# A change to a kernel

A Trainium2 kernel in raw Bass. Each change is traced through the code before it is run; then its result is given, and at the end why.

## The inputs

From the reference program:

~~~python
kernel_name = 'mk_recurrent_d1_jaxref_r8_f6d5a3'
~~~

The reference program's inputs, by name, type and shape:

~~~text
L0_attn_x: float32 [4, 256, 512]
L0_attn_codes_attn: int32 [4, 512, 512]
L0_attn_scales_attn: float32 [4, 512, 8]
L0_attn_codes_gu: int32 [2, 1792, 512]
L0_attn_scales_gu: float32 [2, 1792, 8]
L0_attn_codes_down: int32 [512, 1792]
L0_attn_scales_down: float32 [512, 28]
L0_attn_lora_A_h: float32 [6, 16, 512]
L0_attn_lora_A_down: float32 [16, 1792]
L0_attn_lora_B_attn: float32 [4, 512, 16]
L0_attn_lora_B_gu: float32 [2, 1792, 16]
L0_attn_lora_B_down: float32 [512, 16]
L0_ffn_w1: float32 [1792, 512]
L0_ffn_mean_w1: float32 [1792, 512]
L0_ffn_w2: float32 [512, 1792]
L0_ffn_mean_w2: float32 [512, 1792]
L0_ffn_w3: float32 [1792, 512]
L0_ffn_mean_w3: float32 [1792, 512]
~~~

## The kernel

This version passes the check below. Parts that the changes do not touch are left out, as marked.

~~~python
import concourse.bass as bass
from concourse import mybir
from contextlib import ExitStack
P = 128
TOKENS, HID, INTER, RANK = 1024, 512, 1792, 16
BLOCK = 64
EPS = 1e-5
CHUNKS = INTER // P
HC = HID // P
TT = TOKENS // P
HALF = TOKENS // 2
TRIO = 3 * HID
GATE, UP, DOWN = 0, 1, 2
HI, LO = 0, 1
PASSES = [(HI, HI), (HI, LO), (LO, HI)]
FIRST = 4
UNITS = 3 * FIRST
SCAN_TILES = 5
SCAN_W, SCAN_MEAN = 5, 3
SIGN_SLOTS = 4
POOL_SCAN = []
DVE_SUMS = [3, 4, 6, 8, 9, 11, 13, 14]
SUMS = SCAN_TILES + FIRST
GROUPS = [(0, 1, 2), (3, 4, 5), (6, 7, 8), (9, 10, 11), (12, 13),
          (14, 15), (16, 17, 18), (19, 20, 21), (22, 23, 24), (25, 26, 27)]
LAST = len(GROUPS) - 1
FFN_GROUPS = 5
H_SLOTS = 4
DN_SLOTS = 6
Y_SLOTS = 4
ROWS3 = 96
B0 = CHUNKS
NF4_STEP = 0.30380725860595703
NF4_START = -3.5571088790893555
NF4_RAMPS = [
    (-0.14346742630004883, 2.0353081226348877, 1.8810608386993408),
    (-0.04986381530761719, 0.6367983818054199, 0.5173912048339844),
    (-0.01675271987915039, 0.19196128845214844, 0.11900568008422852),
    (-0.008541107177734375, 0.08733153343200684, 0.03021693229675293),
    (-0.0056018829345703125, 0.048647403717041016, 0.009434223175048828),
]
UNIT_STEP = 0.3038071095943451
UNIT_START = -11.7084379196167
UNIT_RAMPS = [
    (-0.4722309112548828, 6.699328422546387, 6.191615104675293),
    (-0.16413021087646484, 2.096066474914551, 1.7030296325683594),
    (-0.05514240264892578, 0.6318511962890625, 0.39171504974365234),
    (-0.02811431884765625, 0.2874641418457031, 0.09946346282958984),
    (-0.018438339233398438, 0.16012096405029297, 0.031052589416503906),
]
RAMPS = len(NF4_RAMPS)
STAGES = ["D0", 4, 5, 6, "D1", 7, 8, 9, "D2", 10, 11, 12, "D3", 13, "X", "D4", "T", 14, 15, 16, "D5", 17, 18, 19, "D6",
          20, 21, 22, "D7", 23, 24, 25, "D8", 26, 27, "D9"]
BEFORE = dict(zip(STAGES[1:], STAGES))
SPLIT_IN = {"D0": 4, 4: 5, 5: 6, "D1": 7, 7: 8, 8: 9, "D2": 10, 10: 11, 11: 12, "D3": 13, "D4": 14, 14: 15, 15: 16,
            "D5": 17, 17: 18, 18: 19, "D6": 20, 20: 21, 21: 22, "D7": 23, 23: 24, 24: 25, "D8": 26, 26: 27}
ATTN_COUNT = {"D0": (0, 3), 4: (0, 3), 5: (0, 2), 6: (0, 4), "D1": (0, 4), 7: (0, 3), 8: (0, 3), 9: (0, 5),
              "D2": (0, 4), 10: (0, 3), 11: (0, 3), 12: (0, 4), "D3": (0, 7), 13: (3, 0)}
NF4_COUNT = {"X": (5, 0), "D4": (0, 4), "T": (0, 1), 14: (0, 3), 15: (2, 2), 16: (0, 4), "D5": (0, 3), 17: (1, 3),
             18: (2, 2), 19: (0, 4), "D6": (0, 5), 20: (0, 3), 21: (1, 3), 22: (0, 4), "D7": (0, 5), 23: (0, 3),
             24: (0, 4), 25: (0, 4), "D8": (0, 2)}
def ranges(counts):
    found, at = {}, 0
    for stage in STAGES:
        first, after = counts.get(stage, (0, 0))
        found[stage] = (range(at, at + first), range(at + first, at + first + after))
# ... lines 67 to 76 stand in the diff
    if SPLIT_IN.get(stage, 0) >= B0:
        ahead = BEFORE[stage]
        if ahead == "T":
            LORA_SIDE["D4", 6] = SPLIT_IN[stage]
        else:
            LORA_SIDE[ahead, 7 if ahead == "X" else 3 if type(ahead) is int else 6] = SPLIT_IN[stage]
def scan_on_pool(k):
    return k in POOL_SCAN
def pool_tiles(k):
    return sum(t <= k for t in POOL_SCAN)
def dve_tiles(k):
    return k + 1 - pool_tiles(k)
def dve_sums(k):
    return sum(t <= k for t in DVE_SUMS)
def act_sums(k):
    return k + 1 - dve_sums(k)
def gu_count(k, kind=UP):
    if k < FIRST:
        return FIRST * kind + k + 1
    return 2 * FIRST + k - FIRST + 1
def half_count(k, th):
    return 2 * k + th + 1
def block_kernel(nc, x, xT_in, w_in, mean_in, codes_in, scales_in, codes_attn, scale_qkv_in, scale_o_in,
                 A_qkv_in, B_qkv_in, A_o_in, B_o_in, A_gu_in, B_gu_in, A_down_in, B_down_in, out, sign_kept):
    f32, f32r = mybir.dt.float32, mybir.dt.float32r
    i8, u8 = mybir.dt.int8, mybir.dt.uint8
    ALU, ACT, AX = mybir.AluOpType, mybir.ActivationFunctionType, mybir.AxisListType
    x_v = x.rearrange("b s h -> (b s) h").rearrange("(t p) h -> p t h", p=P)
    xT_v = xT_in.rearrange("(q p) t -> p q t", p=P)
    out_v = out.rearrange("(q p) t -> p q t", p=P)
    ctx = ExitStack()
    with ctx:
        def sb(name, shape, dt=f32):
            return ctx.enter_context(nc.sbuf_tensor(name, shape, dt))
        def sem(name):
            return ctx.enter_context(nc.semaphore(name))
        ramp_bias = sb("ramp_bias", [P, 2, RAMPS])
        abs_sums = sb("abs_sums", [P, 3 * SUMS])
        abs_part = sb("abs_part", [P, 3])
        coeff = sb("coeff", [P, 3])
        scale_qkv = sb("scale_qkv", [P, 4, 3, 8])
        xT = sb("xT", [P, 2, HC, TOKENS], f32r)
        with nc.sbuf_tensor("xn", [P, TT, HID], f32) as xn:
            pass
        y = sb("y", [P, HC, TOKENS])
        with nc.sbuf_tensor("silu_gate", [P, H_SLOTS, 2, TOKENS], f32) as silu_gate:
            pass
        with nc.sbuf_tensor("A_down_raw", [P, 2 * TOKENS], f32) as A_down_raw:
            pass
        with nc.sbuf_tensor("h_slots01", [P, 2, 2, TOKENS], f32), \
                nc.sbuf_tensor("B_gu_raw", [P, 2 * TOKENS], f32) as B_gu_raw, \
                nc.sbuf_tensor("A_gu", [P, 2, HC, ROWS3], f32r) as A_gu, \
                nc.sbuf_tensor("A_gu_raw", [P, HC, ROWS3], f32) as A_gu_raw, \
                nc.sbuf_tensor("B_down_raw", [P, HID], f32) as B_down_raw:
            pass
        h = sb("h", [P, H_SLOTS, 2, TOKENS], f32r)
        gu = sb("gu", [P, 2, 2, 2, HID], f32r)
        with nc.sbuf_tensor("dn_units", [P, FIRST, 2, HID], f32), \
                nc.sbuf_tensor("junk", [P, HID], f32) as junk, \
                nc.sbuf_tensor("ident", [P, P], f32) as ident, \
                nc.sbuf_tensor("ones", [P, P], f32) as ones, \
                nc.sbuf_tensor("stats", [P, TT, 6], f32) as stats, \
                nc.sbuf_tensor("moments", [P, TT, 2], f32) as moments, \
                nc.sbuf_tensor("ln", [P, 5, TT], f32) as ln, \
                nc.sbuf_tensor("inv_std", [P, TT], f32) as inv_std, \
                nc.sbuf_tensor("scale_qkv_raw", [P, 4, 3, 8], f32) as scale_qkv_raw:
# ... lines 143 to 203 left out
        def weight32(k, first, end):
            return base[:, k % 2, first:end] if k < B0 else acc[k % 2][:, first:end]
# ... lines 206 to 331 left out
        def _(sp):
# ... lines 333 to 351 left out
            def load_ffn(k):
                if k == 4:
                    sp.wait_ge(gu_lo, 4)
                elif k > 5:
# ... lines 356 to 362 left out
            def load_attn(a):
# ... lines 364 to 366 left out
                elif a > 1:
# ... lines 368 to 376 left out
                        sp.dma_start(scale_o[64 * part:64 * part + 64, :],
                                     scale_o_in[mi, part:part + 1, :].to_broadcast([64, HID])
                                     ).then_inc(scale_o_loaded, 16)
            def load_codes(k):
                if k < B0 + 2:
                    sp.wait_ge(ffn_made, 3 * (B0 - FIRST))
                else:
                    sp.wait_ge(nf4_ramped, RAMPS * (k - 1 - B0))
                sp.dma_start(codes[:, k % 2, :], codes_in[k - B0].rearrange("p m n -> p (m n)")
                             ).then_inc(codes_loaded[k % 2], 16)
            def load_scale(k):
                if k == B0:
                    sp.wait_ge(dn_lo, B0)
                    sp.wait_ge(gu_lo, gu_count(B0 - 1))
                else:
                    sp.wait_ge(nf4_scaled, k - B0)
                for part in range(2):
                    sp.dma_start(scale[64 * part:64 * part + 64, :],
                                 scales_in[k - B0, part:part + 1, :].to_broadcast([64, TRIO])).then_inc(scale_loaded, 16)
            load_scan(0)
            load_scan(1)
            load_unit(0)
            load_scan(2)
            load_unit(1)
            load_scan(3)
            load_unit(2)
            load_scan(4)
            load_unit(3)
            for kind in (UP, DOWN):
                for n in range(SCAN_TILES):
                    load_scan(SCAN_TILES * kind + n)
                    if n > 0:
                        load_unit(FIRST * kind + n - 1)
            sp.dma_start(scale_qkv_raw[:, :, :, :], scale_qkv_in).then_inc(scales_loaded, 16)
            load_ffn(4)
            sum_wait(sp, 3 * SCAN_TILES - 1)
            sp.wait_ge(scan_sign, 3 * SCAN_TILES)
            for n, src in enumerate((A_qkv_in, B_qkv_in, A_o_in, B_o_in)):
                sp.dma_start(attn_raw[:, n, :], src).then_inc(attn_raw_loaded, 16)
            load_attn(0)
            load_ffn(5)
            load_attn(1)
            load_ffn(6)
            load_attn(2)
            load_ffn(7)
            load_ffn(8)
            load_attn(3)
            load_ffn(9)
            load_attn(4)
            load_ffn(10)
            load_attn(5)
            load_ffn(11)
            load_attn(6)
            load_ffn(12)
            sp.wait_ge(down_done, 3 * TT)
            sp.dma_start(A_down_raw[0:ROWS3, 0:INTER], A_down_in).then_inc(A_down_loaded, 16)
            load_attn(7)
            load_ffn(13)
            load_codes(B0)
            load_codes(B0 + 1)
            load_scale(B0)
            sp.wait_ge(down_done, 4 * TT)
            sp.dma_start(B_down_raw[0:ROWS3, :], B_down_in).then_inc(small_loaded, 16)
            sp.dma_start(A_gu_raw[:, :, :], A_gu_in).then_inc(small_loaded, 16)
            sp.dma_start(B_gu_raw[0:ROWS3, 0:INTER], B_gu_in[:, GATE, :]).then_inc(B_gu_loaded, 16)
# ... lines 442 to 452 stand in the diff
                    load_codes(k + 1)
            sp.wait_ge(nf4_added, RAMPS * CHUNKS)
            sp.wait_ge(dn_lo, 2 * CHUNKS - 1)
            sp.dma_start(x_again[:, :, :], xT_v).then_inc(x_again_loaded, 16)
            for t in range(TT):
                hq, sl = tile_slice(t)
                sp.wait_ge(out_ready, t + 1)
                sp.dma_start(out_v[:, hq, sl], y[:, hq, sl]).then_inc(out_stored, 16)
            sp.wait_ge(out_stored, 16 * TT)
        @block.gpsimd
        def _(pool):
            nc.gpsimd.memset(ident[:], 0.0).then_inc(const_ready, 1)
            nc.gpsimd.memset(ones[:], 1.0).then_inc(const_ready, 1)
            pool.wait_ge(const_ready, 2)
            nc.gpsimd.affine_select(out=ident[:], in_=ident[:], compare_op=ALU.not_equal, fill=1.0, base=0,
                                    pattern=[[-1, P]], channel_multiplier=1).then_inc(const_ready, 1)
            def attn_tables():
                sum_wait(pool, 3 * SCAN_TILES - 1)
                pool.wait_ge(scan_sign, 3 * SCAN_TILES)
                nc.gpsimd.memset(MT_acc[:, :, :], 0.0).then_inc(MT_zero, 1)
                pool.wait_ge(MT_zero, 1)
                nc.gpsimd.memset(B_qkv_lo[64:128, :].bitcast(f32), 0.0).then_inc(attn_table_lo, 1)
                pool.wait_ge(attn_table_lo, 1)
                for c in range(HC):
                    nc.gpsimd.tensor_copy(MT_acc[:, c, c * P:(c + 1) * P], ident[:]).then_inc(MT_zero, 1)
                pool.wait_ge(scales_loaded, 16)
                nc.gpsimd.tensor_scalar(scale_qkv[:, :, :, :].rearrange("p m w b -> p (m w b)"),
                                        scale_qkv_raw[:, :, :, :].rearrange("p m w b -> p (m w b)"),
                                        1.0 / 3.0, 0.0, ALU.mult, ALU.add).then_inc(scales_ready, 1)
                pool.wait_ge(attn_table_hi, 2)
                pool.wait_ge(MT_zero, 1 + HC)
                pool.wait_ge(scales_ready, 1)
                nc.gpsimd.tensor_tensor(A_qkv[64:128, :], attn_raw[64:128, 0, :], A_qkv[64:128, :].bitcast(f32),
                                        ALU.subtract).then_inc(attn_table_lo, 1)
                pool.wait_ge(attn_table_lo, 2)
                nc.gpsimd.tensor_tensor(B_qkv_lo[0:64, :], attn_raw[0:64, 1, :], B_qkv_hi[0:64, :].bitcast(f32),
                                        ALU.subtract).then_inc(attn_table_lo, 1)
                pool.wait_ge(attn_table_hi, 4)
                pool.wait_ge(attn_table_lo, 3)
                nc.gpsimd.tensor_tensor(A_o[32:64, :], attn_raw[32:64, 2, :], A_o[32:64, :].bitcast(f32),
                                        ALU.subtract).then_inc(attn_table_lo, 1)
                pool.wait_ge(attn_table_lo, 4)
                nc.gpsimd.tensor_tensor(B_o[64:96, :], attn_raw[64:96, 3, :], B_o[64:96, :].bitcast(f32),
                                        ALU.subtract).then_inc(attn_table_lo, 1)
                pool.wait_ge(attn_table_lo, 5)
            def unit_subtract(u):
                pool.wait_ge(unit_loaded[u], 32)
                nc.gpsimd.tensor_tensor(unit_raw(u), unit_raw(u), unit_base(u), ALU.subtract
                                        ).then_inc(unit_diff_pool, 1)
            def scan_subtract(k):
                scan_loaded(pool, k)
                nc.gpsimd.tensor_tensor(scan_w[:, k % SCAN_W, :], scan_w[:, k % SCAN_W, :], scan_mean[:, k % SCAN_MEAN, :],
                                        ALU.subtract).then_inc(scan_diff_pool, 1)
            def y_add(g):
                for t in range(TT):
                    q = TT * (g - 1) + t
                    hq, sl = tile_slice(t)
                    pool.wait_ge(y_out, TT * g + t + 1)
                    pool.dma_start((y if g < FFN_GROUPS else y2)[:, hq, sl], y_part[:, q % Y_SLOTS, :], accum_op=ALU.add
                                   ).then_inc(y_added[q % Y_SLOTS], 16)
            for kind in (UP, DOWN):
                for n in range(SCAN_TILES):
                    if scan_on_pool(SCAN_TILES * kind + n):
                        scan_subtract(SCAN_TILES * kind + n)
                    if n > 0:
# ... lines 518 to 537 left out
        def _(act):
# ... lines 539 to 584 left out
            def gu_high(k):
                if k < B0:
                    act.wait_ge(ffn_made, 3 * (k - FIRST) + 2)
                else:
                    act.wait_ge(nf4_scaled, k - B0 + 1)
                if k == 4:
                    act.wait_ge(up_done, half_count(1, 1))
                elif k == 5:
# ... lines 593 to 597 left out
            def dn_high(k):
                if k < B0:
                    act.wait_ge(ffn_made, 3 * (k - FIRST) + 3)
                else:
                    act.wait_ge(side_used, SIDES + k - B0 + 1)
# ... lines 603 to 606 left out
                if k >= DN_SLOTS:
                    g = [k - DN_SLOTS in ks for ks in GROUPS].index(True)
                    act.wait_ge(down_done, TT * (g + 1))
                nc.scalar.activation(dn[:, k % DN_SLOTS, HI, :], weight32(k, 2 * HID, TRIO), ACT.Copy).then_inc(dn_hi, 1)
            def silu(k, th):
# ... lines 612 to 616 left out
                nc.scalar.activation(silu_buf(k, th), ps[:, :], ACT.Silu, scale=1.0 if k < B0 else UNIT_STEP
# ... lines 618 to 645 left out
            def attn_step(s):
                a, j = s // RAMPS, s % RAMPS
                slope, _, _ = NF4_RAMPS[j]
                if s < 8 * RAMPS:
                    if j == 0:
                        act.wait_ge(attn_loaded[a % 2], 16 * (a // 2) + 16)
                        if a < 2:
                            act.wait_ge(gu_lo, 7)
                        elif a % 2 == 0:
                            act.wait_ge(attn_scaled, a // 2)
                        else:
                            act.wait_ge(side_used, 6 * (a // 2 - 1) + 2)
                        nc.scalar.activation(attn_acc[:, a % 2, :, :], attn_codes[:, a % 2, :, :], ACT.Copy,
                                             bias=NF4_START, scale=NF4_STEP).then_inc(attn_start, 1)
                    if s < 2:
                        act.wait_ge(dn_lo, 1)
                    else:
                        act.wait_ge(attn_added, s - 1)
                    nc.scalar.activation(attn_ramp[:, s % 2, :, :], attn_codes[:, a % 2, :, :], ACT.Relu,
                                         bias=ramp_bias[:, 0, j:j + 1], scale=slope).then_inc(attn_ramped, 1)
                mi, at = (s - 14) // 10, (s - 14) % 10
                if at == 0 and 0 <= mi < 4:
                    act.wait_ge(side_used, 6 * mi + 1)
                    nc.scalar.activation(w_qkv[:, HI, :], w_qkv32[:, LO, :], ACT.Copy).then_inc(attn_hi, 1)
                    act.wait_ge(side_used, 6 * mi + 2)
                    nc.scalar.activation(w_o[:, HI, :], w_o32[:, LO, :], ACT.Copy).then_inc(attn_hi, 1)
            def nf4_step(s):
                n, j = s // RAMPS, s % RAMPS
                k = B0 + n
                slope, _, _ = UNIT_RAMPS[j]
                if j == 0:
                    act.wait_ge(codes_loaded[k % 2], 16 * (n // 2) + 16)
                if s < 2:
                    act.wait_ge(attn_added, 8 * RAMPS)
                    act.wait_ge(side_used, 6 * 3 + 2)
                else:
                    act.wait_ge(nf4_added, s - 1)
                nc.scalar.activation(ramp[:, s % 2, :], codes[:, k % 2, :], ACT.Relu,
                                     bias=ramp_bias[:, 1, j:j + 1], scale=slope).then_inc(nf4_ramped, 1)
            def steps(stage, part, first=0, end=None):
                for s in ATTN_STEPS[stage][part][first:end]:
                    attn_step(s)
                for s in NF4_STEPS[stage][part][first:end]:
                    nf4_step(s)
            def split(stage):
                if stage in SPLIT_IN:
                    gu_high(SPLIT_IN[stage])
                    dn_high(SPLIT_IN[stage])
            def phase(k):
                if BEFORE[k] == k - 1:
                    h_high(k - 1, 1)
                steps(k, 0)
                steps(k, 1, 0, 1)
                silu(k, 0)
                split(k)
                steps(k, 1, 1, 2)
                silu(k, 1)
                steps(k, 1, 2, 3)
                if k == B0 - 1:
                    MT_high()
                h_high(k, 0)
                steps(k, 1, 3)
            def down_stage(g):
                stage = f"D{g}"
                if type(BEFORE.get(stage, 3)) is int:
                    h_high(BEFORE.get(stage, 3), 1)
                steps(stage, 0)
                for t in range(TT):
# ... lines 714 to 721 stand in the diff
                    nc.scalar.activation(MT[:, HI, c, :], MT_acc[:, c, :], ACT.Copy).then_inc(MT_hi, 1)
            def A_down_high():
                act.wait_ge(A_down_loaded, 16)
                act.wait_ge(dn_lo, FIRST)
                nc.scalar.activation(A_down[0:ROWS3, :], A_down_raw[0:ROWS3, 0:INTER], ACT.Copy).then_inc(A_down_hi, 1)
            def small_high():
                act.wait_ge(small_loaded, 32)
                nc.scalar.activation(B_down_raw[0:ROWS3, :], B_down_raw[0:ROWS3, :], ACT.Copy, scale=1.0 / UNIT_STEP
                                     ).then_inc(small_scaled, 1)
                nc.scalar.activation(A_gu[:, HI, :, :], A_gu_raw[:, :, :], ACT.Copy).then_inc(small_hi, 1)
                act.wait_ge(small_scaled, 1)
                nc.scalar.activation(B_down[0:ROWS3, :], B_down_raw[0:ROWS3, :], ACT.Copy).then_inc(small_hi, 1)
            def B_gu_scale(kind):
                act.wait_ge(B_gu_loaded, 16 * kind + 16)
                nc.scalar.activation(B_gu_raw[0:ROWS3, 0:INTER], B_gu_raw[0:ROWS3, 0:INTER], ACT.Copy,
                                     scale=1.0 / UNIT_STEP).then_inc(B_gu_scaled, 1)
            def B_gu_high(kind):
                act.wait_ge(B_gu_scaled, kind + 1)
                if kind == 0:
                    act.wait_ge(side_done, SIDES)
                nc.scalar.activation(B_gu[0:ROWS3, kind, :], B_gu_raw[0:ROWS3, 0:INTER], ACT.Copy).then_inc(B_gu_hi, 1)
            scan_signs(0)
            for t in range(4):
                x_high(t)
            early_high()
            scan_signs(1)
            for t in range(4, TT):
                x_high(t)
            unit_sum(0)
            early_sign()
            scan_signs(2)
            unit_sum(1)
            scan_signs(3)
            unit_sum(2)
            unit_signs(1)
            unit_sum(3)
            scan_signs(4)
            unit_signs(2)
            unit_high(1)
            unit_signs(3)
            silu(0, 0)
            scan_signs(5)
            unit_high(2)
            silu(0, 1)
            silu(1, 0)
            unit_high(3)
            unit_sum(4)
            silu(1, 1)
            scan_signs(6)
            unit_sum(5)
            silu(2, 0)
            scan_signs(7)
            silu(2, 1)
            scan_signs(8)
            unit_sum(6)
            unit_signs(4)
            unit_sum(7)
            scan_signs(9)
            unit_signs(5)
            silu(3, 0)
            unit_signs(6)
            unit_signs(7)
            unit_high(4)
            silu(3, 1)
            unit_high(5)
            unit_high(6)
            unit_high(7)
            scan_signs(10)
            unit_sum(8)
            scan_signs(11)
            h_high(0, 0)
            scan_signs(12)
            h_high(0, 1)
            unit_sum(9)
            scan_signs(13)
            h_high(1, 0)
            unit_sum(10)
            unit_sum(11)
            h_high(1, 1)
            for u in range(8, 12):
                unit_signs(u)
            scan_signs(14)
            h_high(2, 0)
            unit_high(8)
            unit_high(9)
            h_high(2, 1)
            unit_high(10)
            unit_high(11)
            h_high(3, 0)
            attn_table_high()
            for stage in STAGES[:-1]:
                if stage == "X":
                    h_high(13, 1)
                    steps("X", 0, 0, 2)
                    for t in range(TT):
                        hq, sl = tile_slice(t)
                        act.wait_ge(x1_done, HC if t < HC else TT)
                        nc.scalar.activation(xT[:, HI, hq, sl], x1_ps[t][:, :], ACT.Copy).then_inc(x1_hi, 1)
                        if t == 1:
                            small_high()
# ... lines 822 to 832 stand in the diff
                        A_down_high()
                    if stage == 13:
                        B_gu_scale(GATE)
                        B_gu_high(GATE)
                    if stage == 16:
                        for slot in range(Y_SLOTS):
                            act.wait_ge(y_added[slot], 16 * TT * (FFN_GROUPS - 1) // Y_SLOTS)
                        for hq in range(HC):
# ... lines 841 to 849 stand in the diff
            for which, ramps in enumerate((NF4_RAMPS, UNIT_RAMPS)):
                for j, (_, start, _) in enumerate(ramps):
                    nc.vector.memset(ramp_bias[:, which, j:j + 1], start)
            def scan_subtract(k):
                scan_loaded(dve, k)
                nc.vector.tensor_tensor(scan_w[:, k % SCAN_W, :], scan_w[:, k % SCAN_W, :], scan_mean[:, k % SCAN_MEAN, :],
                                        ALU.subtract).then_inc(scan_diff, 1)
            def scan_sum(k):
                kind, n = k // SCAN_TILES, k % SCAN_TILES
                diff_wait(dve, k)
                nc.vector.tensor_reduce(abs_sums[:, SUMS * kind + n:SUMS * kind + n + 1], scan_w[:, k % SCAN_W, :],
                                        axis=AX.X, op=ALU.add, apply_absolute_value=True).then_inc(scan_abs_dve, 1)
            def unit_subtract(u):
                dve.wait_ge(unit_loaded[u], 32)
                nc.vector.tensor_tensor(unit_raw(u), unit_raw(u), unit_base(u), ALU.subtract
                                        ).then_inc(unit_diff_dve, 1)
            for t in range(TT):
                dve.wait_ge(x_loaded[t // 2], 16)
                nc.vector.bn_stats(stats[:, t, :], xn[:, t, :]).then_inc(ln_step, 1)
            dve.wait_ge(ln_step, TT)
            for t in range(TT):
                last = nc.vector.bn_aggr(moments[:, t, :], stats[:, t, :])
            last.then_inc(xn_ready, 1)
            dve.wait_ge(xn_ready, 1)
            nc.vector.tensor_scalar(ln[:, 0, :], moments[:, :, 1], EPS, None, ALU.add).then_inc(ln_step, 1)
            scan_subtract(0)
            dve.wait_ge(root_done, 1)
            nc.vector.reciprocal(ln[:, 2, :], ln[:, 1, :]).then_inc(xn_ready, 1)
            dve.wait_ge(xn_ready, 2)
            nc.vector.tensor_tensor(ln[:, 2, :], ln[:, 2, :], ln[:, 0, :], ALU.mult).then_inc(xn_ready, 1)
            dve.wait_ge(xn_ready, 3)
            nc.vector.tensor_tensor(ln[:, 2, :], ln[:, 2, :], ln[:, 1, :], ALU.add).then_inc(xn_ready, 1)
            dve.wait_ge(xn_ready, 4)
            nc.vector.tensor_scalar(ln[:, 3, :], ln[:, 2, :], 0.5, None, ALU.mult).then_inc(xn_ready, 1)
            dve.wait_ge(xn_ready, 5)
            nc.vector.reciprocal(inv_std[:, :], ln[:, 3, :]).then_inc(xn_ready, 1)
            dve.wait_ge(xn_ready, 6)
            def normalise(t):
                nc.vector.tensor_scalar(xn[:, t, :], xn[:, t, :], moments[:, t, 0:1], inv_std[:, t:t + 1],
                                        ALU.subtract, ALU.mult).then_inc(xn_ready, 1)
            def x_low(t):
                dve.wait_ge(xT_hi, t + 1)
                nc.vector.tensor_tensor(xT[:, LO, :, t * P:(t + 1) * P],
                                        x_ps[t].rearrange("p (c t) -> p c t", c=HC),
                                        xT[:, HI, :, t * P:(t + 1) * P].bitcast(f32), ALU.subtract).then_inc(xT_lo, 1)
            def take_coeff(m):
                sum_wait(dve, SCAN_TILES * (m + 1) - 1)
                dve.wait_ge(unit_abs, FIRST * (m + 1))
                nc.vector.tensor_reduce(abs_part[:, m:m + 1], abs_sums[:, SUMS * m:SUMS * (m + 1)],
                                        axis=AX.X, op=ALU.add).then_inc(part_ready, 1)
                dve.wait_ge(total_ready, m + 1)
                nc.vector.tensor_scalar(coeff[:, m:m + 1], side_ps[:, m:m + 1], 1.0 / (INTER * HID), None, ALU.mult
                                        ).then_inc(coeff_ready, 1)
                dve.wait_ge(coeff_ready, m + 1)
            def unit_make(u):
                kind = u // FIRST
                dve.wait_ge(unit_sign, u + 1)
                nc.vector.scalar_tensor_tensor(unit_base(u), unit_raw(u), coeff[:, kind:kind + 1], unit_base(u),
                                               ALU.mult, ALU.add).then_inc(unit_made, 1)
            def unit_low(u):
                if u < 2 * FIRST:
                    dve.wait_ge(gu_hi, u + 1)
                else:
                    dve.wait_ge(dn_hi, u - 2 * FIRST + 1)
                nc.vector.tensor_tensor(unit_split(u)[:, LO, :], unit_base(u), unit_split(u)[:, HI, :].bitcast(f32),
                                        ALU.subtract).then_inc(gu_lo if u < 2 * FIRST else dn_lo, 1)
            def ffn_make(k):
                dve.wait_ge(base_loaded[k % 2], 16 * ((k - FIRST) // 2) + 16)
                dve.wait_ge(sign_loaded[k % 2], 16 * ((k - FIRST) // 2) + 16)
                for kind in (GATE, UP, DOWN):
# ... lines 920 to 930 left out
            def lora_add(k):
                dve.wait_ge(nf4_scaled, k - B0 + 1)
                dve.wait_ge(side_done, SIDES + k - B0 + 1)
                nc.vector.tensor_tensor(weight32(k, 2 * HID, TRIO), weight32(k, 2 * HID, TRIO), side_ps[:, :], ALU.add
                                        ).then_inc(side_used, 1)
            def h_make(k, th):
                dve.wait_ge(silu_done, half_count(k, th))
                dve.wait_ge(up_done, half_count(k, th))
                if k < B0:
# ... lines 940 to 1013 left out
            def nf4_step(s):
                n, j = s // RAMPS, s % RAMPS
                k = B0 + n
# ... lines 1017 to 1027 left out
            def steps(stage, part, first=0, end=None):
                for s in ATTN_STEPS[stage][part][first:end]:
                    attn_step(s)
                for s in NF4_STEPS[stage][part][first:end]:
                    nf4_step(s)
            def split(stage):
                if stage in SPLIT_IN:
                    if SPLIT_IN[stage] >= B0:
# ... lines 1036 to 1038 left out
            def make(stage):
                if SPLIT_IN.get(stage, B0) < B0:
                    ffn_make(SPLIT_IN[stage])
            def phase(k):
# ... lines 1043 to 1045 left out
                steps(k, 0)
                if BEFORE[k] == k - 1:
                    h_low(k - 1, 1)
                steps(k, 1, 0, 1)
                split(k)
                steps(k, 1, 1, 2)
                if k == B0 - 1:
                    MT_low(0)
                h_make(k, 0)
                if k == B0 - 1:
                    MT_low(1)
                steps(k, 1, 2, 3)
                h_low(k, 0)
                steps(k, 1, 3)
                if k == B0 - 1:
                    MT_low(2)
                    MT_low(3)
            def down_stage(g):
# ... lines 1064 to 1067 left out
                steps(stage, 0)
                if type(BEFORE.get(stage, 3)) is int:
                    h_low(BEFORE.get(stage, 3), 1)
                steps(stage, 1, 0, 1)
                split(stage)
                steps(stage, 1, 1)
# ... lines 1074 to 1087 left out
            def B_gu_low_rows(kind):
                dve.wait_ge(B_gu_hi, kind + 1)
                nc.vector.tensor_tensor(B_gu[64:96, kind, :], B_gu_raw[64:96, 0:INTER],
                                        B_gu[64:96, kind, :].bitcast(f32), ALU.subtract).then_inc(B_gu_lo, 1)
# ... lines 1092 to 1128 left out
            unit_low(2)
            unit_make(3)
            scan_subtract(6)
            unit_low(3)
            scan_sum(6)
            scan_subtract(7)
            scan_subtract(8)
            scan_sum(8)
            scan_subtract(9)
            scan_sum(9)
            take_coeff(UP)
            unit_make(4)
            unit_make(5)
            unit_low(4)
            unit_make(6)
            unit_low(5)
            unit_make(7)
            unit_low(6)
            scan_subtract(10)
            unit_low(7)
            scan_subtract(11)
            scan_sum(11)
            h_make(0, 0)
            scan_subtract(12)
            h_low(0, 0)
            h_make(0, 1)
            scan_subtract(13)
            h_low(0, 1)
            scan_sum(13)
            h_make(1, 0)
            scan_subtract(14)
            h_low(1, 0)
            scan_sum(14)
            h_make(1, 1)
            h_low(1, 1)
            take_coeff(DOWN)
            unit_make(8)
            unit_make(9)
            h_make(2, 0)
            unit_make(10)
            h_low(2, 0)
            unit_make(11)
            h_make(2, 1)
            unit_low(8)
            h_low(2, 1)
            unit_low(9)
            unit_low(10)
            h_make(3, 0)
            unit_low(11)
            h_low(3, 0)
            for stage in STAGES[:-1]:
                if stage == "X":
                    h_make(13, 1)
                    steps("X", 0, 0, 1)
                    h_low(13, 1)
                    steps("X", 0, 1, 2)
                    for t in range(TT):
                        hq, sl = tile_slice(t)
                        dve.wait_ge(x1_hi, t + 1)
                        nc.vector.tensor_tensor(xT[:, LO, hq, sl], x1_ps[t][:, :], xT[:, HI, hq, sl].bitcast(f32),
                                                ALU.subtract).then_inc(x1_lo, 1)
                        if t == 2:
                            small_low()
                        if t == 6:
                            B_gu_low_rows(GATE)
# ... lines 1194 to 1213 stand in the diff
                hq, sl = tile_slice(t)
                n = TT * LAST + t
                dve.wait_ge(down_done, n + 1)
                dve.wait_ge(z_ready, 2 * t + 2)
                nc.vector.scalar_tensor_tensor(y[:, hq, sl], down_ps[n % 3][:, :], UNIT_STEP, y[:, hq, sl],
                                               ALU.mult, ALU.mult).then_inc(gated, 1)
                dve.wait_ge(gated, t + 1)
                nc.vector.tensor_tensor(y[:, hq, sl], y[:, hq, sl], y2[:, hq, sl], ALU.add).then_inc(out_ready, 1)
        @block.tensor
        def _(pe):
            pe.wait_ge(const_ready, 3)
            for t in range(TT):
                pe.wait_ge(xn_ready, 6 + t + 1)
                for c in range(HC):
                    last = nc.tensor.matmul(x_ps[t][:, c * P:(c + 1) * P], xn[:, t, c * P:(c + 1) * P], ident[:],
                                            is_transpose=True, start=(c == 0), stop=(c == HC - 1))
                last.then_inc(xT_tr, 1)
            def early_mean(th):
                pe.wait_ge(gu_lo, 1)
                pe.wait_ge(xT_lo, TT // 2 * (th + 1))
                for hc in range(HC):
                    for w_part, x_part in PASSES:
                        nc.tensor.matmul(early_ps[th][:, :], gu_weight(0, GATE)[:, w_part, hc * P:(hc + 1) * P],
                                         xT[:, x_part, hc, th * HALF:(th + 1) * HALF],
                                         start=(hc == 0 and w_part == x_part == HI),
                                         stop=(hc == HC - 1 and w_part == LO))
            def early_signs(th):
                pe.wait_ge(unit_sign, 1)
                for hc in range(HC):
                    for x_part in (HI, LO):
                        last = nc.tensor.matmul(up_ps[th][:, :], sign_T[:, hc * P:(hc + 1) * P],
                                                xT[:, x_part, hc, th * HALF:(th + 1) * HALF],
                                                start=(hc == 0 and x_part == HI), stop=(hc == HC - 1 and x_part == LO))
                last.then_inc(gate_done, 1)
            def total(m):
                pe.wait_ge(part_ready, m + 1)
                nc.tensor.matmul(side_ps[:, m:m + 1], ones[:], abs_part[:, m:m + 1], start=True, stop=True
                                 ).then_inc(total_ready, 1)
            def project(k, kind, th):
                if kind == GATE or k < FIRST:
                    pe.wait_ge(gu_lo, gu_count(k, kind))
                if kind == GATE:
                    if k == FIRST:
                        pe.wait_ge(h_lo, half_count(k - 1, th))
                    elif k > 1:
                        pe.wait_ge(silu_done, half_count(k - 1, th))
                elif k == 0:
                    pe.wait_ge(early_part, th + 1)
                elif k == 1:
                    pe.wait_ge(silu_done, half_count(FIRST - 1, th))
                else:
                    pe.wait_ge(h_lo, half_count(k - 2 if k < FIRST else k - 1, th))
                ps = gate_ps[th] if kind == GATE else up_bank(k, th)
                w = gu_weight(k, kind)
                for hc in range(HC):
                    for w_part, x_part in PASSES:
                        last = nc.tensor.matmul(ps[:, :], w[:, w_part, hc * P:(hc + 1) * P],
                                                xT[:, x_part, hc, th * HALF:(th + 1) * HALF],
                                                start=(hc == 0 and w_part == x_part == HI),
                                                stop=(k < B0 and hc == HC - 1 and w_part == LO))
                if k >= B0:
                    pe.wait_ge(T_lo, th + 1)
                    pe.wait_ge(B_gu_lo, kind + 1)
                    c = k - B0
                    last = nc.tensor.matmul(ps[:, :], B_gu[0:ROWS3, kind, c * P:(c + 1) * P],
                                            T3[0:ROWS3, th * HALF:(th + 1) * HALF], start=False, stop=True)
                last.then_inc(gate_done if kind == GATE else up_done, 1)
            def down(g, t):
                th, hq = t // HC, t % HC
                n = TT * g + t
                ks = GROUPS[g]
# ... lines 1285 to 1292 left out
                elif n >= 3:
# ... lines 1294 to 1321 left out
            def lora_down(k):
                pe.wait_ge(side_used, SIDES + k - B0)
                if k == B0:
# ... lines 1325 to 1327 left out
                c = k - B0
                nc.tensor.matmul(side_ps[:, :], A_down[0:ROWS3, c * P:(c + 1) * P], B_down[0:ROWS3, :],
                                 start=True, stop=True).then_inc(side_done, 1)
            def aside(stage, slot):
                for n, place in enumerate(ATTN_SIDE):
                    if place == (stage, slot):
                        if n % 6 == 0:
                            lora_qkv(n // 6)
                        elif n % 6 == 1:
# ... lines 1337 to 1341 left out
            def phase(k):
# ... lines 1343 to 1346 left out
                project(k, UP, 0)
                aside(k, 2)
                project(k, UP, 1)
# ... lines 1350 to 1388 left out
            for c in range(1, FIRST):
                project(c, GATE, 0)
                if c == FIRST - 1:
                    total(UP)
                project(c, GATE, 1)
            for c in range(FIRST):
                project(c, UP, 0)
                project(c, UP, 1)
                if c == 2:
                    total(DOWN)
            for stage in STAGES:
                if stage == "X":
                    x1_stage()
                elif stage == "T":
                    rank_stage()
                elif type(stage) is int:
# ... lines 1405 to 1407 left out
def kernel(**inputs):
# ... lines 1409 to 1415 left out
    def down_tiles(w):
        return w.T.reshape(CHUNKS, P, HID)
# ... lines 1418 to 1434 left out
    B_gu3 = [rows_at([(32 * s + 16 * m, B_gu[m].T) for s in range(3)], INTER)[0:ROWS3] for m in range(2)]
    arrays = {
        "x": x,
        "xT": x.reshape(TOKENS, HID).T,
# ... lines 1439 to 1441 left out
        "scales": np.concatenate([project_scales(scales_gu[0]), project_scales(scales_gu[1]),
                                  get("attn_scales_down").T.reshape(CHUNKS, 2, HID)], 2),
        "codes_attn": np.stack([codes_attn[0], codes_attn[1], codes_attn[2], codes_attn[3].T], 1
                               ).reshape(HC, P, 4, HID).astype(np.uint8),
        "scale_qkv": scales_attn[0:3].reshape(3, HC, P, 8).transpose(2, 1, 0, 3),
        "scale_o": scales_attn[3].T.reshape(HC, 2, HID),
# ... lines 1448 to 1450 left out
        "B_o": rows_at([(32 * s, B_attn[3].T) for s in range(3)], HID),
# ... lines 1452 to 1454 left out
        "B_down": rows_at([(32 * s, B_down.T) for s in range(3)], HID)[0:ROWS3],
# ... lines 1456 to 1464 left out
    return np.ascontiguousarray(result.results[0]["out"].T).reshape(x.shape)
~~~

## The check

Each version is built for the chip and then run in the instruction-level simulator with its race detector on. The run must end, and the outputs must be finite and agree with the reference within bounds. A version can fail by a data race, a semaphore race, a deadlock, NaN or inf, wrong values, a read of memory that it has not written, or a refusal by the build. The simulator fills memory that was never written with NaN and refuses most reads of bytes that still belong to an earlier tile.

## Change 1, to the kernel above

~~~diff
--- before.py
+++ after.py
@@ -67,10 +67,10 @@
         at += first + after
     return found
 ATTN_STEPS, NF4_STEPS = ranges(ATTN_COUNT), ranges(NF4_COUNT)
-ATTN_SIDE = [(4, 3), ("D1", 0), (7, 0), (7, 2), (7, 3), (8, 0),
-             (8, 2), (8, 3), (9, 3), ("D2", 2), ("D2", 4), ("D2", 6),
-             ("D2", 7), (10, 0), (11, 2), (12, 0), (12, 2), (12, 3),
-             ("D3", 0), ("D3", 2), ("D3", 6), ("D3", 7), (13, 0), (13, 1)]
+ATTN_SIDE = [(4, 3), ("D1", 0), (7, 0), (7, 2), (7, 3), (8, 1),
+             (8, 2), (8, 3), ("D2", 1), ("D2", 3), ("D2", 5), ("D2", 7),
+             (10, 0), (10, 1), (11, 3), (12, 1), (12, 2), ("D3", 0),
+             ("D3", 1), ("D3", 3), ("D3", 6), ("D3", 7), (13, 0), (13, 1)]
 SIDES = len(ATTN_SIDE)
 LORA_SIDE = {}
 for stage in STAGES:
@@ -442,11 +442,11 @@
             sp.wait_ge(x1_lo, TT)
             sp.wait_ge(MT_lo, HC)
             sp.dma_start(y2[:, :, :], xT[:, HI, :, :].bitcast(f32)).then_inc(y2_copied, 16)
-            load_scale(B0 + 1)
-            load_codes(B0 + 2)
             sp.wait_ge(B_gu_hi, 1)
             sp.wait_ge(B_gu_lo, 1)
             sp.dma_start(B_gu_raw[0:ROWS3, 0:INTER], B_gu_in[:, UP, :]).then_inc(B_gu_loaded, 16)
+            load_scale(B0 + 1)
+            load_codes(B0 + 2)
             for k in range(B0 + 2, 2 * CHUNKS):
                 load_scale(k)
                 if k + 1 < 2 * CHUNKS:
@@ -714,8 +714,10 @@
                     y_evict(g, t)
                     if t == 1:
                         split(stage)
-                    else:
+                    elif len(GROUPS[g]) == 3:
                         steps(stage, 1, max(t - 1, 0), max(t, 1) if t < TT - 1 else None)
+                    elif t % 2 == 1:
+                        steps(stage, 1, t // 2 - 1, t // 2 if t < TT - 1 else None)
             def MT_high():
                 for c in range(HC):
                     act.wait_ge(side_used, SIDES - HC + c + 1)
@@ -822,11 +824,13 @@
                         if t < RAMPS - 2:
                             steps("X", 0, t + 2, t + 3)
                 elif stage == "T":
-                    steps("T", 1)
                     for th in range(2):
                         act.wait_ge(T_done, th + 1)
                         nc.scalar.activation(T3[0:ROWS3, th * HALF:(th + 1) * HALF], up_ps[th][0:ROWS3, :], ACT.Copy
                                              ).then_inc(T_hi, 1)
+                    B_gu_scale(UP)
+                    B_gu_high(UP)
+                    steps("T", 1)
                 elif type(stage) is int:
                     phase(stage)
                     if stage == 11:
@@ -841,9 +845,6 @@
                             nc.scalar.activation(y[:, hq, :], y[:, hq, :], ACT.Silu).then_inc(y_silu, 1)
                 else:
                     down_stage(int(stage[1]))
-                    if stage == "D4":
-                        B_gu_scale(UP)
-                        B_gu_high(UP)
             h_high(27, 1)
         @block.vector
         def _(dve):
@@ -1194,20 +1195,19 @@
                         if t < RAMPS - 2:
                             steps("X", 0, t + 2, t + 3)
                 elif stage == "T":
-                    steps("T", 1)
                     for th in range(2):
                         dve.wait_ge(T_hi, th + 1)
                         sl = slice(th * HALF, (th + 1) * HALF)
                         nc.vector.tensor_tensor(T3[32:64, sl], up_ps[th][32:64, :], T3[32:64, sl].bitcast(f32),
                                                 ALU.subtract).then_inc(T_lo, 1)
+                    B_gu_low_rows(UP)
+                    steps("T", 1)
                 elif type(stage) is int:
                     phase(stage)
                     if stage == 11:
                         A_down_low()
                 else:
                     down_stage(int(stage[1]))
-                    if stage == "D4":
-                        B_gu_low_rows(UP)
             h_make(27, 1)
             h_low(27, 1)
             for t in range(TT):
~~~

### Trace

1. The diff, hunk by hunk.
 - ATTN_SIDE: the places of the 24 attention side products on the PE queue; this touches the timing of `side_ps`, `side_done` and `side_used`.
 - SP: the UP load of `B_gu_raw` moves ahead of `load_scale(B0 + 1)` and `load_codes(B0 + 2)`.
 - ACT `down_stage`: for two-chunk groups the steps are issued at t = 3, 5, 7 only.
 - ACT stage T: the `T3` copies come first, then `B_gu_scale(UP)` and `B_gu_high(UP)`, then the step; the two calls leave D4.
 - DVE stage T: the same reordering, with `B_gu_low_rows(UP)` moved in from D4.

2. ATTN_SIDE. The new list has four rows of 6, 6, 6 and 6 entries, so SIDES stays 24 and `6 * mi + 1` keeps its meaning. Stage order is monotone: 4, D1, 7, 7, 7, 8, 8, 8, D2 (1, 3, 5, 7), 10, 10, 11, 12, 12, D3 (0, 1, 3, 6, 7), 13, 13. Slot 1 of an integer stage was already used by `(13, 1)`, and slots 0 to 3 were all in use. Odd D slots such as `("D2", 7)` and `("D3", 7)` existed, but the dispatch of `("D2", 1)`, `("D2", 3)`, `("D2", 5)` lies in omitted lines of `down_stage`. The DVE placement of the consumers is omitted too, so this hunk cannot be decided fully from print.

3. SP hunk. Does the earlier UP load overwrite `B_gu_raw` while GATE rows are still read? Its waits moved with it: `B_gu_hi` 1 follows ACT's read of the GATE rows in stage 13, and `B_gu_lo` 1 follows DVE's subtract after t = 6 of X. Both producers run before `x1_lo` reaches TT, for which SP has already waited, so the move adds no new blocking. `load_scale(B0 + 1)` then waits for `nf4_scaled` 1, and `load_codes(B0 + 2)` for `nf4_ramped` 5, which ACT's five X steps supply. The load does not depend on either, so no cycle arises here.

4. Stage T. STAGES runs "X", "D4", "T". ACT copies T3 at `T_done` 1 and 2, then scales UP rows once `B_gu_loaded` is 32, in place, and `B_gu_high` waits for `B_gu_scaled` 2. DVE subtracts T after `T_hi`, then waits for `B_gu_hi` 2, then runs its step. ACT and DVE keep the same relative order: ACT never waits inside these calls for a DVE call placed later. On the PE side `project` for chunk 14 waits for `B_gu_lo` 2 only in stage 14 (UP), after T. Rows 64:96 of B_gu have writer order through `B_gu_hi`. This hunk raises no fault in the printed lines.

5. ACT `down_stage`, which indices are covered? Two-chunk groups are g = 4 `(12, 13)` and g = 5 `(14, 15)`. NF4 steps: X takes 0 to 4, so D4 `(0, 4)` takes s = 5, 6, 7, 8; T takes 9; 14 takes 10 to 12; 15 takes 13 to 16; 16 takes 17 to 20; D5 takes 21 to 23. At t = 3 the slice is `0:1`, at t = 5 `1:2`, at t = 7 `2:None`. So D4 issues s = 5 at t = 3, 6 at t = 5, 7 and 8 at t = 7. Nothing is lost or repeated. t = 1 takes `split(stage)` first.

6. Does the move past `split` matter? Before the change s = 5 was issued at t = 0 and the split came at t = 1. Now `split("D4")` comes first, and s = 5 only after `y_evict(4, 3)`. On ACT, `split("D4")` calls `gu_high(14)` and `dn_high(14)`. `gu_high(14)` waits for `nf4_scaled` 1, supplied after the X steps. `dn_high(14)` has
 `act.wait_ge(side_used, SIDES + k - B0 + 1)`, which is 24 + 0 + 1 = 25.

7. Who supplies 25? The attention sides account for SIDES = 24, as `lora_down(14)` shows by waiting for `side_used` at `SIDES + k - B0` = 24 before it starts. The 25th increment is `lora_add(14)` on DVE, after `side_done` 25 from `lora_down(14)`, placed at `LORA_SIDE["X", 7]`. In DVE's `split`, the branch `if SPLIT_IN[stage] >= B0:` is where lora work for the chunk belongs; the three lines after it are omitted.

8. DVE's order in D4 is unchanged by the diff:
 `steps(stage, 1, 0, 1)`, then `split(stage)`, then `steps(stage, 1, 1)`.
 So DVE runs `nf4_step(5)` before the D4 split. That body is partly omitted, but ACT's `act.wait_ge(nf4_added, s - 1)` before it writes `ramp[:, s % 2, :]` means that DVE step s - 2 is the last reader of the slot, so DVE step s consumes the ramp of ACT step s. With s = 5 DVE needs the ramp at `nf4_ramped` 6.

9. The cycle: ACT is stopped at `dn_high(14)` for `side_used` 25. DVE is stopped in `nf4_step(5)` for `nf4_ramped` 6. ACT's sixth ramp sits behind `dn_high(14)` on ACT's queue, which the Trainium skill calls strict FIFO for ScalarE, and its sequencer wait stops later work. `lora_add(14)` sits behind `nf4_step(5)` on DVE. Could another engine break it? `nf4_ramped` is incremented only by ACT's `nf4_step`, and `side_used` by `lora_add` or the already counted sides. Nothing on PE, SP or Pool supplies either.

10. Could the omitted three lines at the head of DVE's `down_stage` hold `lora_add(14)`? DVE `split` is where the `>= B0` branch stands and every integer phase uses the same order: step `0:1` then split on both engines. The only reading in which step 5 does not wait would leave the ramp read unordered, a race instead. D5 has the same shape: ACT's `dn_high(17)` needs `side_used` 28, while DVE steps s = 21 first. D4 is met earlier.

11. Weighing. The certain fault is the ACT/DVE cycle in D4, on every schedule, since it follows from queue order alone. The ATTN_SIDE placement is not fully traceable, and an earlier stall there would give the same result. The forecast is that the version hangs in D4.

Verdict before the run: it deadlocks (chance of passing: 6 in 100).

### Result

The version deadlocked.

~~~text
DeadlockException: Deadlock detected!
simulate(): machine quiescent with 41 timeline(s) still parked — deadlock:
  core 0 I-1194: parked on SemWait { wait: SyncWait { sync_type: semaphore, id: 190, ant_name: Some("side_used"), wait_mode: sem_ge_imm, wait_value: Some(25), wait_reg: None }, receive_overhead_ns: 4 }
  core 0 I-2390: parked on SemWait { wait: SyncWait { sync_type: semaphore, id: 215, ant_name: Some("nf4_ramped"), wait_mode: sem_ge_imm, wait_value: Some(6), wait_reg: None }, receive_overhead_ns: 7 }
  core 0 I-277: parked on SemWait { wait: SyncWait { sync_type: semaphore, id: 217, ant_name: Some("nf4_scaled"), wait_mode: sem_ge_imm, wait_value: Some(2), wait_reg: None }, receive_overhead_ns: 0 }
  core 0 I-4302: parked on SemWait { wait: SyncWait { sync_type: semaphore, id: 166, ant_name: Some("y_out"), wait_mode: sem_ge_imm, wait_value: Some(35), wait_reg: None }, receive_overhead_ns: 29 }
[cut]
~~~

## Trying a fix

Step 9 found this cycle: ACT awaits `side_used` 25 in `dn_high(14)`, DVE awaits `nf4_ramped` 6. Waits on `nf4_scaled` 2 and `y_out` 35 follow; the message is cut. The first step must precede ACT's split, in D5 too; later steps keep odd tiles.

~~~diff
--- before.py
+++ after.py
@@ -717,6 +717,6 @@
                     elif len(GROUPS[g]) == 3:
                         steps(stage, 1, max(t - 1, 0), max(t, 1) if t < TT - 1 else None)
-                    elif t % 2 == 1:
-                        steps(stage, 1, t // 2 - 1, t // 2 if t < TT - 1 else None)
+                    elif t == 0 or t % 2 == 1:
+                        steps(stage, 1, t // 2, t // 2 + 1 if t < TT - 1 else None)
             def MT_high():
                 for c in range(HC):
~~~

D4 now issues step 5 at t = 0, then 6, 7 and 8 at t = 3, 5 and 7; D5 issues 21, 22 and 23 at t = 0, 3 and 5. Each step occurs once, and both engines put the first before the split. The run already passed the attention sides. The remaining risk is the reordered stage T and its earlier UP load, whose printed waits show no cycle, or a race in left-out lines. Chance of passing: 90 in 100.

The patched version failed with a data race.

~~~text
RaceCondition: Single-core race (core 0)
WRITE(silu_gate) without proper synchronization with prior op READ(B_gu_raw) which is Activation instruction #293, but this WRITE is only synchronized with Activation instructions through #292.
Prior Instruction I-1230 : ACT Activation wait:S[B_gu_scaled]>=2 out=[dt.float32r@B_gu_set+1792:[[3584, 96], [1, 1792]]] in=[dt.float32@B_gu_raw_set:[[2048, 96], [1, 1792]], 0, 1, 0] func=ActivationFunctionType.Copy  update:S[B_gu_hi]++1
Current Instruction I-1237 : ACT Activation wait:S[gate_done]>=29 out=[dt.float32@silu_gate_set+5120:[[8192, 128], [1, 512]]] in=[dt.float32@gate_ps0_set:[[512, 128], [1, 512]], 0, 0.3038071095943451, 0] func=ActivationFunctionType.Silu  update:S[silu_done]++1
~~~

### A second try, on top of the first

The first fault is gone; the D4 cycle had hidden this race. ACT I-1230 is `B_gu_high(UP)` reading `B_gu_raw`; I-1237 is `silu(14, 0)`, whose output at element 5120 of `silu_gate` lies in slot 2, elements 4096 to 6143, shared with `B_gu_raw`. Its wait for `gate_done` 29 reaches back through PE to `T_lo`. Before change 1, DVE passed `B_gu_hi` 2 in D4, before its T subtracts, so `T_lo` covered both readers. Now `B_gu_low_rows(UP)` follows `T_lo`, and GATE waits only for `B_gu_lo` 1. DVE's own read of rows 64:96 is therefore exposed too. ACT must wait for `B_gu_lo` 2, which also implies `B_gu_hi` 2, before stage 14. Placed after `steps("T", 1)`, the wait covers both readers and keeps the new order.

~~~diff
--- before.py
+++ after.py
@@ -832,4 +832,5 @@
                     B_gu_high(UP)
                     steps("T", 1)
+                    act.wait_ge(B_gu_lo, 2)
                 elif type(stage) is int:
                     phase(stage)
~~~

DVE raises `B_gu_lo` to 2 after `B_gu_hi` 2 and before its step 9, so the ACT wait needs nothing that ACT issues later, and no cycle arises. It orders the overwrite in `silu(14, 0)` after ACT's and DVE's reads. No count changes, and the wait adds no semaphore. What remains is another ordering that the old place of `T_lo` carried, perhaps into left-out lines. Chance of passing: 86 in 100.

The patched version passed the check.

The run confirms that the D4 cycle is gone and that the wait orders both reads of `B_gu_raw` before the overwrite; the patched version was not run on a chip. The patch cures both faults, but holds ACT's `nf4_step(10)` too, which does not need it. The first D4 and D5 steps return to t = 0. "ACT must wait for `B_gu_lo` 2" is too strong: PE could wait for it in `project(14, GATE, 0)`. So is "The first step must precede ACT's split": it holds only while DVE keeps its order. No run tested each hunk alone.

## Why change 1 failed

Plain code order decides the first fault: where this engine's `split` waits for work that the partner does in its own `split`, whatever the partner needs from this engine before that has to stand before that wait. Before the change, ACT issued that step at t = 0. ACT had already passed `MT_high`'s wait for `side_used` 24 in stage 13, so only `lora_add(14)` was missing. Its call is left out; it must lie behind the wait at which DVE is parked. A chip would hang too, since each wait stays unmet; the Trainium skill's page on debugging hangs lists unsatisfiable semaphore waits as a cause.

The second fault falls under the rule for shared bytes: a new write has to be ordered after every read of the old tenant. A semaphore carries only what its engine did or had waited for before raising it, so moving ACT's `T3` copies ahead of `B_gu_high(UP)` and DVE's `T3` subtracts ahead of `B_gu_low_rows(UP)` took both reads of `B_gu_raw` out of what `silu(14, 0)` inherits, with no wait deleted. On a chip, too, nothing would hold ACT's overwrite for DVE's read.

The trace in hindsight. The forecast of a hang in D4 was right. Steps 5 to 9 decided it. One detail of step 10 is false: it speaks of three omitted lines at the head of DVE's `down_stage`, but four are left out, 1064 to 1067. The argument does not depend on that count.

Steps 7, 8 and 10 rest on left-out lines: the three lines in DVE's `split`, the head of its `down_stage` and most of `nf4_step`. The parked wait for `nf4_ramped` settles that DVE's step 5 waits for the ramp. Step 2's doubt about `ATTN_SIDE` is settled for the simulator: the patched version keeps that list, as it keeps the SP reordering of step 3.

Step 4 missed the second fault, so its last sentence, that the hunk raises no fault in the printed lines, is false. It followed the rows of `B_gu` and the waits for a cycle, but not the bytes that `B_gu_raw` shares with `silu_gate`, nor what `T_lo` had ordered. The second try rests on left-out lines too: the first waits of `silu`, the body of `silu_buf` and the GATE calls in PE's `phase`. The race message settles that the write goes to `silu_gate` and that no wait there covers ACT's read. The patched version keeps the UP calls in T with one more wait. The D5 cycle of step 10 was not reached in the failing version; the patched version removes its cause.

To carry over. When a change moves a step past a blocking `split` on one engine, compare the order of the same step and split on the partner engine, and check that no wait in the split depends on work the partner does only after that step. When a change moves work past a semaphore increment, also ask which later overwrite of shared bytes relied on that increment to cover it.
